# A change to a kernel

A Trainium2 kernel in raw Bass. Each change is traced through the code before it is run; then its result is given, and at the end why.

## The inputs

The reference program's inputs, by name, type and shape:

~~~text
L0_attn_x: float32 [1, 2048, 128]
L0_attn_Wq: float32 [128, 128]
L0_attn_bq: float32 [128]
L0_attn_Wk: float32 [128, 128]
L0_attn_Wv: float32 [128, 128]
L0_attn_bv: float32 [128]
L0_attn_Wo: float32 [128, 128]
L0_attn_bo: float32 [128]
L0_attn_lna_w: float32 [128]
L0_attn_lnb_w: float32 [128]
L0_attn_lnc_w: float32 [8]
L0_attn_lnd_w: float32 [8]
L0_attn_lq_w: float32 [8, 8]
L0_attn_lq_b: float32 [8]
L0_attn_lk_w: float32 [8, 8]
L0_attn_lk_b: float32 [8]
L0_attn_lv_w: float32 [8, 8]
L0_attn_lv_b: float32 [8]
L0_attn_threshold: float32 []
L0_attn_temp_base: float32 []
L0_attn_factor: float32 []
L0_ffn_router_w: float32 [8, 128]
L0_ffn_w_fc: float32 [8, 128, 512]
L0_ffn_b_fc: float32 [8, 512]
L0_ffn_w_proj: float32 [8, 512, 128]
L0_ffn_b_proj: float32 [8, 128]
L0_c: float32 [1, 128]
L0_wmod: float32 [128, 768]
L1_attn_W_in: float32 [64, 128]
L1_attn_W_out: float32 [128, 64]
L1_attn_log_decay: float32 [32]
L1_attn_frequencies: float32 [32]
L1_ffn_Wr: float32 [128, 8]
L1_ffn_br: float32 [8]
L1_ffn_ln_g: float32 [128]
L1_ffn_ln_b: float32 [128]
L1_ffn_W1: float32 [8, 128, 512]
L1_ffn_b1: float32 [8, 512]
L1_ffn_W2: float32 [8, 512, 128]
L1_ffn_b2: float32 [8, 128]
L1_c: float32 [1, 128]
L1_wmod: float32 [128, 768]
~~~

## The kernel

This version passes the check below. Parts that the changes do not touch are left out, as marked.

~~~python
from contextlib import ExitStack
import numpy as np
import concourse.bass as bass
from concourse import mybir
F32 = mybir.dt.float32
BF16 = mybir.dt.bfloat16
I32 = mybir.dt.int32
U32 = mybir.dt.uint32
ALU = mybir.AluOpType
ACT = mybir.ActivationFunctionType
AX = mybir.AxisListType
P = 128
D = 128
N = 2048
NT = N // P
# ... lines 16 to 27 left out
NA = -(-WINDOWS[2] // P)
# ... lines 29 to 43 left out
GROUPS = {"far": (NA, NT, 2), "near": (0, NA, 2), "all": (0, NT, 1)}
# ... lines 45 to 49 left out
CHUNKS = {"far": [(a, min(a + 4, NT)) for a in range(NA, NT, 4)], "near": [(0, NA)],
          "all": [(a, a + 4) for a in range(0, NT, 4)]}
ARRIVAL = CHUNKS["far"] + CHUNKS["near"]
# ... lines 53 to 76 left out
def build_adaln(nc, A, out, rows0, rows1, back):
    ctx = ExitStack()
    with ctx:
# ... lines 80 to 82 left out
        def sem(name):
            if name not in sems:
                sems[name] = ctx.enter_context(nc.semaphore(name))
            return sems[name]
        token_rows = sb("token_rows", [P, NT, ROW1])
        xn = token_rows[:, :, 0:D]
        x = token_rows[:, :, D + 1:2 * D + 1]
        place_of = token_rows[:, :, IDX].bitcast(I32)
# ... lines 91 to 104 left out
        before = sb("before", [P, P], BF16)
# ... lines 106 to 226 left out
            return ap.rearrange("(a n) -> a n", a=1)
        x_tiles = A["L0_attn_x"].rearrange("a (j p) c -> p (a j) c", p=P)
        out_rows = out.rearrange("a n c -> (a n) c")
        NTILE = {0: T0, 1: T1}
        NTH = {"far": 1, "near": 2, "all": 3}
        QUADS = {"far": 0, "near": -(-(NT - NA) // 4)}
        ROWS = {0: rows0, 1: rows1}
        TURN_BANK = {"far": 3, "near": 2}
        LOGIT_AT = {"far": (5, 0), "near": (3, 0)}
        COUNT_AT = {"far": ((7, 0), (7, 256)), "near": ((2, 0), (3, 256)), "all": ((3, 0), (4, 0))}
        def tiles_before(l):
            return T0 if l else 0
        def earlier(l, r):
            return len(range(r, T0, RING)) if l else 0
        WIDTH = {0: ROW0, 1: ROW1}
        def h_bank(l, t):
            return t % 2 if l == 0 and isinstance(t, int) and t < PRO[0] else None
        def load_experts(eng, l):
            names = (("L0_ffn_w_fc", "L0_ffn_w_proj", "L0_ffn_b_proj"), ("L1_ffn_W1", "L1_ffn_W2", "L1_ffn_b2"))[l]
            eng.dma_start(w_in[:], A[names[0]].rearrange("e c h -> c e h")).then_inc(sem(f"ld_experts{l}"), 16)
            eng.dma_start(w_out[:], A[names[1]].rearrange("e (b p) c -> p (e b) c", p=P)).then_inc(sem(f"ld_experts{l}"), 16)
            eng.dma_start(b_out[:], A[names[2]].partition_broadcast(P)).then_inc(sem(f"ld_experts{l}"), 16)
        def clear_rows(eng, l):
            flat = ROWS[l].rearrange("(p r) c -> p (r c)", p=P)
            left, at = flat.shape[1], 0
            while left:
                n = min(left, 4 * ROW0)
                eng.dma_start(flat[:, at:at + n], blank[:, 0:n // ROW0, :].rearrange("p r c -> p (r c)")).then_inc(sem(f"cleared{l}"), 16)
                at, left = at + n, left - n
        def clears(l):
            return -(-NTILE[l] * WIDTH[l] // (4 * ROW0))
        @block.sync
        def _(sp):
            load(sp, x[:, 0:NA, :], x_tiles[:, 0:NA, :], "x_attn")
            for r, a in ((ROW_C0, A["L0_c"]), (ROW_C1, A["L1_c"]), (ROW_BQ, col(A["L0_attn_bq"])),
                         (ROW_BV, col(A["L0_attn_bv"])), (ROW_LNA, col(A["L0_attn_lna_w"])),
                         (ROW_LNB, col(A["L0_attn_lnb_w"])), (ROW_G, col(A["L1_ffn_ln_g"])),
                         (ROW_B, col(A["L1_ffn_ln_b"]))):
                load(sp, rows[r:r + 1, :], a, "rows")
            load(sp, rows[ROW_ROUTER:NROW, :], A["L0_ffn_router_w"], "rows")
            load(sp, wmod[:, 0, :], A["L0_wmod"], "wmod0")
            for k, w in enumerate(("Wq", "Wk", "Wv", "Wo")):
                load(sp, wnat[:, k, :], A["L0_attn_" + w], "wnat")
            for k, name in enumerate(("lq_b", "lk_b", "lv_b", "lnc_w", "lnd_w")):
                load(sp, small[:, k, :], A["L0_attn_" + name].partition_broadcast(P), "small")
            for f in range(4):
                load(sp, fcol[f * NF:(f + 1) * NF, 0:1], A["L1_attn_frequencies"].rearrange("(n a) -> n a", a=1), "recur")
                load(sp, fcol[f * NF:(f + 1) * NF, 1:2], A["L1_attn_log_decay"].rearrange("(n a) -> n a", a=1), "recur")
            for f, r in enumerate((0, 1, 1, 0)):
                load(sp, win_n[f * NF:(f + 1) * NF, :], A["L1_attn_W_in"][r * NF:(r + 1) * NF, :], "recur")
            load(sp, wo_s[:], A["L1_attn_W_out"], "recur")
            load(sp, wrl[:], A["L1_ffn_Wr"], "recur")
            for l, name in enumerate(("L0_ffn_b_fc", "L1_ffn_b1")):
                load(sp, b_inr[:, l, :], A[name].rearrange("e (b p) -> (e b) p", p=P), "recur")
            load(sp, wmod[:, 1, :], A["L1_wmod"], "wmod1")
            load(sp, x[:, NA:NT, :], x_tiles[:, NA:NT, :], "x_rest")
            sp.wait_ge(sem("blank_set"), 1)
            clear_rows(sp, 0)
            clear_rows(sp, 1)
            load_experts(sp, 0)
            def sorted_tiles(l):
                T = NTILE[l]
                src = ROWS[l].rearrange("(t p) c -> p t c", p=P)
                def load_tile(k, c):
                    sp.dma_start(xs[:, c % RING, :], src[:, bass.ds(RING * k + c, 1), 0:D]).then_inc(
                        sem(f"xs_loaded{c % RING}"), 16)
                def load_rest(k, c):
                    n = (2, REST)[l]
                    sp.dma_start(rest[c % RING][:, 0:n], src[:, bass.ds(RING * k + c, 1), D:D + n]).then_inc(
                        sem(f"rest_loaded{c % RING}"), 16)
                def step(k, c):
                    sp.wait_ge(sem("xs_used"), RING * k + (c + 1) + tiles_before(l))
                    load_tile(k, c + RING)
                def next_rest(k, c):
                    sp.wait_ge(sem(f"ys_sent{c % RING}"), 16 * (k + (c // RING + 1 + earlier(l, c % RING))))
                    load_rest(k + 1, c)
                def rounds(lo, hi, at):
                    with sp.Fori(lo, hi) as k:
                        for c in range(at, at + RING):
                            step(k, c)
                            next_rest(k - 1, c)
                def wait_scattered(g):
                    lo, hi, experts = GROUPS[g]
                    sp.wait_ge(sem("scattered_" + g), 16 * (hi - lo) * experts)
                def wait_sent(tiles):
                    for r in range(RING):
                        sp.wait_ge(sem(f"ys_sent{r}"), 16 * len(range(r, tiles, RING)))
                def load_back(q):
                    lo, hi = ARRIVAL[q]
                    for k, y in enumerate((y0, y1)):
                        sp.dma_start(y[:, lo:hi, :], back[k * N + lo * P:k * N + hi * P, :].rearrange("(j p) c -> p j c", p=P)
                                     ).then_inc(sem(f"back_loaded{q}"), 16)
                wait_scattered(("far", "all")[l])
                for c in range(RING):
                    load_tile(0, c)
                for c in range(RING):
                    load_rest(0, c)
                for c in range(RING):
                    step(0, c)
                if l == 0:
                    at = TFULL % RING
                    for t in range(RING, RING + at):
                        step(0, t)
                        next_rest(0, t - RING)
                    turn = TFULL // RING - 1
                    rounds(1, turn, at)
                    wait_scattered("near")
                    whole = (T - RING - at) // RING
                    rounds(turn, whole, at)
                else:
                    at, whole = 0, (T - RING) // RING
                    rounds(1, whole, 0)
                for t in range(RING * whole + at, T):
                    if t + RING < T:
                        step(0, t)
                    next_rest(0, t - RING)
                    if l == 0 and t == TMIXED + RING - 1:
                        wait_sent(TMIXED)
                        for q in range(len(CHUNKS["far"])):
                            load_back(q)
                if l == 0:
                    wait_sent(T)
                    load_back(len(CHUNKS["far"]))
                    load_experts(sp, 1)
            sorted_tiles(0)
            sorted_tiles(1)
        @block.gpsimd
        def _(pool):
            pool.memset(ident[:], 0.0).then_inc(sem("p_fill"), 1)
            pool.memset(pick[:], 0.0).then_inc(sem("p_fill"), 1)
            pool.memset(pick4[:], 0.0).then_inc(sem("p_fill"), 1)
            pool.memset(blockm[:], 1.0).then_inc(sem("p_fill"), 1)
            pool.memset(block4[:], 1.0).then_inc(sem("p_fill"), 1)
            pool.memset(omap[:], 0.0).then_inc(sem("p_fill"), 1)
            pool.memset(ones[:], 1.0).then_inc(sem("p_fill"), 1)
            pool.wait_ge(sem("p_fill"), 7)
            pool.affine_select(out=ident[:], in_=ident[:], compare_op=ALU.not_equal, fill=1.0, base=0,
                               pattern=[[-1, P]], channel_multiplier=1).then_inc(sem("ident_set"), 1)
            pool.affine_select(out=pick[:], in_=pick[:], compare_op=ALU.not_equal, fill=1.0, base=0,
                               pattern=[[0, HEADS], [-1, HD]], channel_multiplier=1).then_inc(sem("pick_set"), 1)
            pool.affine_select(out=pick4[:], in_=pick4[:], compare_op=ALU.not_equal, fill=1.0, base=0,
                               pattern=[[0, 4], [-1, OROW]], channel_multiplier=1).then_inc(sem("pick_set"), 1)
            pool.affine_select(out=blockm[:], in_=blockm[:], compare_op=ALU.is_ge, fill=0.0, base=0,
                               pattern=[[-HD, HEADS], [0, HD]], channel_multiplier=1).then_inc(sem("p_block"), 1)
            pool.affine_select(out=block4[:], in_=block4[:], compare_op=ALU.is_ge, fill=0.0, base=0,
                               pattern=[[-OROW, 4], [0, HD]], channel_multiplier=1).then_inc(sem("p_block"), 1)
            pool.wait_ge(sem("p_block"), 2)
            pool.affine_select(out=blockm[:], in_=blockm[:], compare_op=ALU.is_ge, fill=0.0, base=HD - 1,
                               pattern=[[HD, HEADS], [0, HD]], channel_multiplier=-1).then_inc(sem("block_set"), 1)
            pool.affine_select(out=block4[:], in_=block4[:], compare_op=ALU.is_ge, fill=0.0, base=OROW - 1,
                               pattern=[[OROW, 4], [0, HD]], channel_multiplier=-1).then_inc(sem("block_set"), 1)
            pool.affine_select(out=omap[:, :, 0:HD + 1], in_=omap[:, :, 0:HD + 1], compare_op=ALU.not_equal, fill=1.0, base=0,
                               pattern=[[-OROW, 4], [-1, HD + 1]], channel_multiplier=1).then_inc(sem("block_set"), 1)
            pool.memset(stack[:].bitcast(F32), 0.0).then_inc(sem("stack_clear"), 1)
            pool.wait_ge(sem("stack_clear"), 1)
            pool.memset(stack[:, :, 1:2], -1.0).then_inc(sem("stack_clear"), 1)
            pool.memset(vpx[:], 1.0).then_inc(sem("stack_clear"), 1)
            pool.memset(blank[:], 0.0).then_inc(sem("stack_clear"), 1)
            pool.wait_ge(sem("stack_clear"), 4)
            pool.memset(blank[:].bitcast(I32)[:, :, IDX], NOWHERE).then_inc(sem("blank_set"), 1)
            pool.memset(att[0][:], 0.0).then_inc(sem("state_set"), 1)
            pool.memset(cw[:, 0:1], float(W0)).then_inc(sem("state_set"), 1)
            pool.memset(flags[:], 0.0).then_inc(sem("state_set"), 1)
            pool.memset(mx[:], 0.0).then_inc(sem("max_free"), 2)
            pool.wait_ge(sem("cols_set"), 1)
            pool.tensor_scalar(bias_b[:, 0, :], ones[:], cols[:, ROW_BQ:ROW_BQ + 1], None, ALU.mult).then_inc(sem("bias_set"), 1)
            pool.tensor_scalar(bias_b[:, 1, :], ones[:], cols[:, ROW_BV:ROW_BV + 1], None, ALU.mult).then_inc(sem("bias_set"), 1)
            for k, name in enumerate(("threshold", "factor", "temp_base")):
                load(pool, scal[:, k:k + 1], A["L0_attn_" + name].partition_broadcast(P), "temps")
            load(pool, bo_row[:], A["L0_attn_bo"].partition_broadcast(P), "scalars")
            load(pool, br_row[:], A["L1_ffn_br"].partition_broadcast(P), "scalars")
            exact = dict(allow_small_or_imprecise_dtypes=True)
            pool.iota(kidx[:], pattern=[[1, NATT]], base=0, channel_multiplier=0, **exact).then_inc(sem("kidx_set"), 1)
            pool.iota(ridx[:], pattern=[[P, NA]], base=0, channel_multiplier=1, **exact).then_inc(sem("kidx_set"), 1)
            for g in GROUPS:
                pool.memset(keep[g][:], 1.0).then_inc(sem("p_fill"), 1)
            pool.wait_ge(sem("p_fill"), 7 + len(GROUPS))
            pool.affine_select(out=before[:], in_=ones[:], compare_op=ALU.is_gt, fill=0.0, base=0,
                               pattern=[[1, P]], channel_multiplier=-1).then_inc(sem("tables_set"), 1)
            for g, (lo, hi, _) in GROUPS.items():
                pool.affine_select(out=keep[g][:], in_=keep[g][:], compare_op=ALU.is_gt, fill=0.0, base=0,
                                   pattern=[[0, NE], [1, hi - lo]], channel_multiplier=0).then_inc(sem("tables_set"), 1)
            pool.iota(e_rank[:], pattern=[[-1, NE]], base=NE, channel_multiplier=0, **exact).then_inc(sem("tables_set"), 1)
            pool.iota(step128[:], pattern=[[P, NT]], base=0, channel_multiplier=0, **exact).then_inc(sem("tables_set"), 1)
            pool.memset(bound_w[:], 1.0).then_inc(sem("tables_set"), 1)
            pool.memset(token_rows[:, :, GATE + 1:ROW1], 0.0).then_inc(sem("places_set"), 1)
            def set_places(lo, hi, base):
                pool.iota(place_of[:, lo:hi], pattern=[[P, hi - lo]], base=base + lo * P, channel_multiplier=1
                          ).then_inc(sem("places_set"), 1)
            set_places(0, NT, 0)
            pool.iota(tidx[:], pattern=[[1, TMAX]], base=0, channel_multiplier=0, **exact).then_inc(sem("tables_set"), 1)
            for m in range(NPOW):
                ins = pool.memset(pow2[:, m:m + 1], float(1 << m))
            ins.then_inc(sem("tables_set"), 1)
            steps = [0]
            def then(ins):
                steps[0] += 1
                ins.then_inc(sem("p_step"), 1)
                pool.wait_ge(sem("p_step"), steps[0])
            pool.wait_ge(sem("kidx_set"), 2)
            pool.tensor_scalar(rowm[:], ridx[:], float(W0), None, ALU.is_lt).then_inc(sem("state_set"), 1)
            pool.wait_ge(sem("ld_temps"), 16 * 3)
            then(pool.tensor_copy(tsc[:, 0:1], scal[:, 2:3]))
            for k in (1, 2):
                then(pool.tensor_scalar(tsc[:, k:k + 1], tsc[:, k - 1:k], 0.005, None, ALU.add))
            then(pool.tensor_scalar(tsc[:, 3:6], tsc[:, 0:3], 0.0, None, ALU.is_gt))
            then(pool.tensor_scalar(tsc[:, 0:3], tsc[:, 0:3], 1e-30, -1.0, ALU.max, ALU.add))
            then(pool.tensor_tensor(tsc[:, 0:3], tsc[:, 0:3], tsc[:, 3:6], ALU.mult))
            then(pool.tensor_scalar(tsc[:, 0:3], tsc[:, 0:3], 1.0, None, ALU.add))
            pool.tensor_scalar(tsc[:, 3:6], tsc[:, 0:3], float(HD * LN_EPS), None, ALU.mult).then_inc(sem("state_set"), 1)
            def ready_to_send(g, l):
                pool.wait_ge(sem("slots_" + g), 1)
                pool.wait_ge(sem("rows_" + g), len(CHUNKS[g]) if l else 1)
                if l:
                    pool.wait_ge(sem("gates_all"), 1)
                pool.wait_ge(sem(f"cleared{l}"), 16 * clears(l))
            def send_row(g, l, k, j):
                pool.indirect_dma_start(ROWS[l], bass.IndirectOffsetOnAxis(ap=posu[:, k, j:j + 1], axis=0),
                                        token_rows[:, j, 0:WIDTH[l]], None).then_inc(sem("scattered_" + g), 16)
            def send_tile(l, t):
                r = t % RING
                n = t // RING + 1 + earlier(l, r)
                where, rows_ = ((back, 2 * N), (out_rows, N))[l]
                pool.wait_ge(sem(f"rest_loaded{r}"), 16 * n)
                pool.wait_ge(sem(("ys_biased", "ys_ready")[l]), t + 1)
                pool.indirect_dma_start(where, bass.IndirectOffsetOnAxis(ap=target[r], axis=0),
                                        ys[:, r, :], None, bounds_check=rows_ - 1, oob_is_err=False
                                        ).then_inc(sem(f"ys_sent{r}"), 16)
            H = P // 2
            pool.wait_ge(sem("ld_recur"), 16 * 16)
            pool.wait_ge(sem("tables_set"), 6 + len(GROUPS))
            pool.wait_ge(sem("state_set"), 5)
            pool.wait_ge(sem("places_set"), 2)
            then(pool.memset(bound_w[:, NE - 1:2 * NE:NE], float(1 - NE)))
            then(pool.tensor_scalar(win_n[96:128, :], win_n[96:128, :], -1.0, None, ALU.mult))
            wr, wi = wo_s[:, 0:NF], wo_s[:, NF:2 * NF]
            for a, parts in enumerate((((wr, 1.0), (wi, 1.0), (wi, 1.0), (wr, -1.0)),
                                       ((wi, 1.0), (wr, -1.0), (wr, -1.0), (wi, -1.0)))):
                for q, (src, sign) in enumerate(parts):
                    ins = pool.tensor_scalar(wo_n[:, a, q * NF:(q + 1) * NF], src, sign, None, ALU.mult)
            ins.then_inc(sem("recur_rows"), 1)
            then(pool.tensor_scalar(ph[:, 0, 0:1], fcol[:, 0:1], float(np.float32(0.1)), None, ALU.mult))
            then(pool.tensor_scalar(ph[:, 1, :], pow2[:], ph[:, 0, 0:1], None, ALU.mult))
            then(pool.tensor_scalar(ph[:, 2, :], ph[:, 1, :], float(1 / TWO_PI), ROUNDER, ALU.mult, ALU.add))
            then(pool.tensor_scalar(ph[:, 2, :], ph[:, 2, :], -ROUNDER, None, ALU.add))
            for part in (TP1, TP2, TP3):
                then(pool.tensor_scalar(ph[:, 4, :], ph[:, 2, :], -part, None, ALU.mult))
                then(pool.tensor_tensor(ph[:, 3, :], ph[:, 1 if part == TP1 else 3, :], ph[:, 4, :], ALU.add))
            lim = 3.1415925
            then(pool.tensor_scalar(ph[:, 4, :], ph[:, 3, :], lim, -lim, ALU.min, ALU.max))
            then(pool.tensor_scalar(ph[:, 5, :], ph[:, 4, :], 0.0, 2.0, ALU.max, ALU.mult))
            then(pool.tensor_tensor(ph[:, 5, :], ph[:, 5, :], ph[:, 4, :], ALU.subtract))
            pool.tensor_scalar(ph[:, 5, :], ph[:, 5, :], -1.0, float(np.pi / 2), ALU.mult, ALU.add).then_inc(sem("angles"), 1)
            pool.wait_ge(sem("mod_made"), 2)
            pool.memset(oT, 0.0).then_inc(sem("oT_clear"), 1)
            pool.wait_ge(sem("oT_clear"), 1)
            then(pool.memset(rotx[0:H, 0:1], 1.0))
            then(pool.memset(rotx[H:P, 0:1], 0.0))
            then(pool.memset(roty[0:H, 0:1], 0.0))
            then(pool.memset(roty[H:P, 0:1], -1.0))
            pool.wait_ge(sem("ks_act"), 4)
            for k, p0 in enumerate((0, STK)):
                pool.memset(ks[p0:p0 + 1, :, WINDOWS[1]:NATT], MASKED).then_inc(sem("ks_masked"), 1)
                pool.wait_ge(sem("ks_masked"), k + 1)
            pool.wait_ge(sem("sines"), 1)
            c_, s_, cc, ss, t_ = ph[:, 7, :], ph[:, 6, :], turn[:, 2, :], turn[:, 3, :], turn[:, 4, :]
            then(pool.tensor_tensor(cc, c_, c_, ALU.mult))
            then(pool.tensor_tensor(ss, s_, s_, ALU.mult))
            then(pool.tensor_tensor(t_, cc, ss, ALU.add))
            then(pool.tensor_scalar(t_, t_, -0.5, 1.5, ALU.mult, ALU.add))
            then(pool.tensor_tensor(turn[:, 0, :], c_, t_, ALU.mult))
            then(pool.tensor_tensor(turn[:, 1, :], s_, t_, ALU.mult))
            for m in range(NPOW - 2):
                if m == NPOW - 4:
                    pool.wait_ge(sem("q_stack"), 2)
                L = 1 << m
                c, sn = turn[:, 0, m:m + 1], turn[:, 1, m:m + 1]
                X, Y, tc, ts = rotx[:, 0:L], roty[:, 0:L], tmp_c[:, 0:L], tmp_s[:, 0:L]
                pool.tensor_scalar(tc, X, c, None, ALU.mult)
                then(pool.tensor_scalar(ts, Y, sn, None, ALU.mult))
                then(pool.tensor_tensor(rotx[:, L:2 * L], tc, ts, ALU.subtract))
                pool.tensor_scalar(tc, X, sn, None, ALU.mult)
                then(pool.tensor_scalar(ts, Y, c, None, ALU.mult))
                ins = pool.tensor_tensor(roty[:, L:2 * L], tc, ts, ALU.add)
                if m < NPOW - 3:
                    then(ins)
            ins.then_inc(sem("rotations"), 1)
            ready_to_send("far", 0)
            sent = 0
            for k in range(2):
                if k:
                    pool.wait_ge(sem("scattered_far"), 16 * sent)
# ... lines 519 to 526 stand in the diff
                send_tile(0, t)
            ready_to_send("near", 0)
            for k in range(2):
                if k:
                    pool.wait_ge(sem("scattered_near"), 16 * NA)
                    set_places(0, NA, N)
                    pool.wait_ge(sem("places_set"), 4)
                for j in range(NA):
                    send_row("near", 0, k, j)
                send_tile(0, NEAR_AT + k)
            for t in range(NEAR_AT + 2, T0):
                send_tile(0, t)
            pool.wait_ge(sem("scattered_near"), 16 * 2 * NA)
            set_places(0, NT, 0)
            pool.wait_ge(sem("places_set"), 5)
            ready_to_send("all", 1)
            for j in range(NT):
                send_row("all", 1, 0, j)
            for t in range(T1):
                send_tile(1, t)
            for r in range(RING):
                pool.wait_ge(sem(f"ys_sent{r}"), 16 * (len(range(r, T0, RING)) + len(range(r, T1, RING))))
        @block.scalar
        def _(act):
            for k, name in enumerate(("lq_w", "lk_w", "lv_w")):
                load(act, ln[k * HD:(k + 1) * HD, :], A["L0_attn_" + name], "lmaps")
            act.wait_ge(sem("t_cols"), 1)
            act.copy(cols[:], ps[:, 0, 0:NROW]).then_inc(sem("cols_set"), 1)
            act.wait_ge(sem("cols_set"), 1)
            act.activation(silu[:, 0, :], cols[:, 0:2], ACT.Exp, scale=-1.0).then_inc(sem("silu_exp"), 1)
            act.wait_ge(sem("w_mapped"), 1)
            for k, r in enumerate((ROW_LNA, ROW_LNB, ROW_LNB)):
                act.activation(wT[:, k, :], ps[:, 1, k * D:(k + 1) * D], ACT.Identity, scale=cols[:, r:r + 1]).then_inc(sem("wT_set"), 1)
            act.copy(wT[:, 3, :], ps[:, 1, 3 * D:4 * D]).then_inc(sem("wT_set"), 1)
            m0 = modrow[0][:].rearrange("p a c -> p (a c)")
            act.wait_ge(sem("mod_made"), 1)
            act.copy(m0[:, 256:768], ps[:, 4, :]).then_inc(sem("mod_read"), 1)
            act.copy(modcol[0][:], ps[:, 5, 0:6]).then_inc(sem("mod_read"), 1)
            act.wait_ge(sem("n2"), 1)
            act.copy(m0[:, 0:256], ps[:, 3, 0:256]).then_inc(sem("mod_read"), 1)
            act.wait_ge(sem("queries"), 1)
            act.activation(att_d[:], qp[:].rearrange("p g o -> p (g o)"), ACT.Square).then_inc(sem("squared"), 1)
            act.wait_ge(sem("mod_made"), 2)
            mr_f = modrow[1][:].rearrange("p a c -> p (a c)")
            act.copy(mr_f[:, 0:512], ps[:, 1, :]).then_inc(sem("late_read"), 1)
            act.copy(mr_f[:, 512:768], ps[:, 2, 0:256]).then_inc(sem("late_read"), 1)
            act.copy(modcol[1][:], ps[:, 3, 0:6]).then_inc(sem("late_read"), 1)
            act.wait_ge(sem("t_recur"), 1)
            for k, t in enumerate((winT, wox, woy)):
                act.copy(t[:], ps[:, 0, k * D:(k + 1) * D]).then_inc(sem("late_read"), 1)
            act.copy(b_in[:].rearrange("p l e b -> p (l e b)"), ps[:, 0, 3 * D:3 * D + 2 * NE * NB]).then_inc(sem("late_read"), 1)
            def turned(g, bank, n):
                return psb[:, bank, 0:2 * NATT].rearrange("p (a n) -> p a n", a=2)[:, :, 0:n]
            for g in range(4):
                act.wait_ge(sem("kstackT"), g + 1)
                act.copy(ks[:, 2 * g:2 * g + 2, :], turned(g, g, NATT)).then_inc(sem("ks_act"), 1)
            def stack_copy(it, step):
                g, n = step % 4, -(-WINDOWS[it] // P) * P
                act.wait_ge(sem("stackT"), 8 * it + step + 1)
                act.copy(qs[:, 2 * g:2 * g + 2, 0:n], turned(g, 6 + g % 2, n)).then_inc(sem("qs_act"), 1)
            def softmax_exp(it):
                nj, nw = -(-WINDOWS[it] // P), WINDOWS[it]
                def exps(lo, hi):
                    for h in range(lo, hi):
                        b = h % 2
                        if h >= NPROBS:
                            act.wait_ge(sem("weighed"), 4 * it + (h - NPROBS) // 4 + 1)
                        act.wait_ge(sem("st_ready"), HEADS * it + h + 1)
                        act.activation(probs[h % NPROBS][:, 0:nj, 0:nw], ps[:, 3 * b:3 * b + nj, 0:nw], ACT.Exp
                                       ).then_inc(sem("probs_ready"), 1)
                def take(g):
                    act.wait_ge(sem("weighed"), 4 * it + g + 1)
                    act.wait_ge(sem("oT_clear"), 1)
                    act.copy(oT[:, g, 0:nw], ps[:, 6 + g % 2, 0:nw]).then_inc(sem("o_taken"), 1)
                exps(0, 2)
                stack_copy(it, 7)
                exps(2, 8)
                take(0)
                exps(8, 12)
                take(1)
                exps(12, 16)
# ... lines 608 to 626 left out
            for it in range(3):
                if it == 1:
                    router_rows("far")
                    act.wait_ge(sem("hT_used"), 4)
                    act.copy(lg[:, NA:NT, :], ps[:, LOGIT_AT["far"][0], 0:(NT - NA) * NE].rearrange("p (j e) -> p j e", e=NE)
# ... lines 632 to 638 left out
                if it == 2:
                    gap_exp("far")
# ... lines 641 to 647 left out
            def experts(l):
# ... lines 649 to 681 left out
            experts(0)
# ... lines 683 to 694 left out
            nfar = len(CHUNKS["far"])
# ... lines 696 to 720 left out
            experts(1)
        @block.tensor
        def _(pe):
# ... lines 724 to 787 left out
            def attend(it):
# ... lines 789 to 872 left out
                for g in range(3):
# ... lines 874 to 879 left out
                    if it == 1 and g == 0:
                        count("far")
# ... lines 882 to 894 left out
            def router_far():
                lo, hi, _ = GROUPS["far"]
                pe.wait_ge(sem("rows_far"), 1)
                steps = -(-(hi - lo) // 4)
                def turn(q):
                    if q >= 2:
                        pe.wait_ge(sem("hT"), q - 1)
                    for j in range(4 * q, min(4 * q + 4, hi - lo)):
                        mm = pe.transpose(ps[:, TURN_BANK["far"] + q % 2, (j % 4) * P:(j % 4 + 1) * P], xn[:, lo + j, :], ident[:])
                    mm.then_inc(sem("turned"), 1)
                turn(0)
                for q in range(steps):
# ... lines 907 to 909 left out
                    for j in range(4 * q, min(4 * q + 4, hi - lo)):
                        mm = pe.matmul(ps[:, LOGIT_AT["far"][0], j * NE:(j + 1) * NE], hTr[:, q % 2, (j % 4) * P:(j % 4 + 1) * P],
# ... lines 912 to 949 left out
            def experts(l):
# ... lines 951 to 983 left out
                pe.wait_ge(sem("slots_" + ("far", "all")[l]), 1)
# ... lines 985 to 1020 left out
            experts(0)
# ... lines 1022 to 1034 left out
            nfar = len(CHUNKS["far"])
# ... lines 1036 to 1059 left out
            experts(1)
        @block.vector
        def _(v):
# ... lines 1063 to 1215 left out
            def read_logits(g):
                lo, hi, experts = GROUPS[g]
                n = hi - lo
                pl = ps[:, LOGIT_AT["near"][0] if experts == 2 else 2, 0:n * NE].rearrange("p (j e) -> p j e", e=NE)
                if experts == 2:
# ... lines 1221 to 1225 left out
            def choose(g):
                lo, hi, experts = GROUPS[g]
                n = hi - lo
                s = slice(lo, hi)
                if g == "far":
# ... lines 1231 to 1233 left out
                if experts == 2:
# ... lines 1235 to 1241 left out
            def read_counts(g):
                lo, hi, experts = GROUPS[g]
# ... lines 1244 to 1249 left out
            def row_sizes(g):
                lo, hi, experts = GROUPS[g]
# ... lines 1252 to 1260 left out
            def plan_far():
                n, inc, tot, cmp_t = row_sizes("far")
# ... lines 1263 to 1297 left out
            def place(g):
                lo, hi, experts = GROUPS[g]
                n = hi - lo
                s = slice(lo, hi)
                if experts == 2:
# ... lines 1303 to 1310 left out
                for k in range(experts):
# ... lines 1312 to 1314 left out
                    if k < experts - 1:
# ... lines 1316 to 1325 left out
            def gates(g):
                lo, hi, experts = GROUPS[g]
                s = slice(lo, hi)
                if experts == 2:
# ... lines 1330 to 1333 left out
                else:
                    v.wait_ge(sem("lg_exp"), 1)
                    then(v.tensor_reduce(posf[:], lg2[:], AX.X, ALU.add))
                    signal(v.reciprocal(token_rows[:, :, GATE], posf[:]), "gates_all", 1)
# ... lines 1338 to 1398 left out
            def attend(it, r=None):
# ... lines 1400 to 1440 left out
                if it == 1:
                    choose("far")
# ... lines 1443 to 1448 left out
                    read_counts("far")
                    plan_far()
                    place("far")
# ... lines 1452 to 1466 left out
                gates("far")
# ... lines 1468 to 1493 left out
            def experts(l):
# ... lines 1495 to 1578 left out
            experts(0)
            gates("near")
            nfar = len(CHUNKS["far"])
# ... lines 1582 to 1623 left out
            experts(1)
# ... lines 1625 to 1642 left out
~~~

## The check

Each version is built for the chip and then run in the instruction-level simulator with its race detector on. The run must end, and the outputs must be finite and agree with the reference within bounds. A version can fail by a data race, a semaphore race, a deadlock, NaN or inf, wrong values, a read of memory that it has not written, or a refusal by the build. The simulator fills memory that was never written with NaN and refuses most reads of bytes that still belong to an earlier tile.

## Change 1, to the kernel above

~~~diff
--- before.py
+++ after.py
@@ -519,8 +519,8 @@
                     set_places(NA, NT, N)
                     pool.wait_ge(sem("places_set"), 3)
                 for j in range(NA, NT):
-                    if j > NA:
-                        pool.wait_ge(sem("scattered_far"), 16 * sent)
+                    if j > NA + 1:
+                        pool.wait_ge(sem("scattered_far"), 16 * (sent - 1))
                     send_row("far", 0, k, j)
                     sent += 1
             for t in range(NEAR_AT):
~~~

### Trace

1. Inventory. The single hunk sits in the far send loop on the gpsimd queue. The guard goes from `j > NA` to `j > NA + 1`, and the waited value from `16 * sent` to `16 * (sent - 1)`. It touches the semaphore `scattered_far`, the scatters reading `token_rows[:, j, 0:WIDTH[0]]` and `posu[:, k, j]`, and the DRAM destination `rows0`. No shape, bank, tag or operand changes.

2. Trip counts. `NT` is 2048 / 128 = 16. The `WINDOWS` line is left out, but `ps[:, 3 * b:3 * b + nj]` with b in {0, 1} fits three banks per buffer, so NA is taken as 3 for the arithmetic. Each pass then sends j = 3..15, which is 13 rows, and two passes make 26.

3. Old loop, pass k = 0. At j = 3 there is no wait, and sent becomes 1. At j = 4 the wait is 16, at j = 5 it is 32, and at j = 15 it is 192 with 12 issued. Each wait equals everything issued so far, so exactly one set of increments can satisfy it.

4. New loop, k = 0. At j = 3 and j = 4 there is no wait, so scatters 1 and 2 are both outstanding. At j = 5, sent = 2 and the wait is 16, while up to 32 increments are in flight. At j = 10, sent = 7 and the wait is 96, with 112 issued. At j = 15, sent = 12 and the wait is 176, with 192 issued.

5. New loop, k = 1. The untouched `pool.wait_ge(sem("scattered_far"), 16 * sent)` waits 208 with 13 issued, which is complete. At j = 3 and j = 4 there is no wait. At j = 5, sent = 15 and the wait is 224 with 240 issued. The last is j = 15: sent = 25, wait 384, 400 issued. The final total is 416.

6. Question: does the wait of 16 at j = 5 mean that scatter 1 landed? Both scatters increment `scattered_far`. The Trainium skill's DMA page says that each of the 16 engines posts its own +1 as its share lands, and that with two DMAs in flight on one semaphore, early completions of the later one can fill the count for the earlier one. Sharing the gpsimd queue gives no completion order. For instance, 10 increments from scatter 1 and 6 from scatter 2 reach 16 with scatter 1 unfinished. Different increments can therefore meet this wait, and the same holds at every later trip from j = 5 on.

7. Could something else order scatter 2 behind scatter 1? `ready_to_send("far", 0)` runs once before the loop. Between `send_row` calls at j = 3 and j = 4 no instruction stands other than the next send. `send_tile` comes only after the loop. The overlap is open in the printed lines.

8. Comparison with the near loop: it issues NA rows with no wait between them, then waits `16 * NA`, the whole outstanding amount (48 for NA = 3). At the end it waits `16 * 2 * NA`. Those values can be reached only by every increment, so that overlap differs in kind from the partial wait in step 6.

9. Question: are bytes harmed by the overlap? `set_places(NA, NT, N)` rewrites the far places only after the full 208, so pass 0 sources are stable. Different j read different slices of `token_rows` and `posu`. Destination rows come from `place`, whose lines are left out; near scatters already overlap one another on the same `rows0`, with only their own indices to separate them. No new conflicting bytes appear.

10. Question: does a later consumer see an incomplete far scatter? `wait_scattered("far")` on sync waits 16 * 13 * 2 = 416, the full total. The later `set_places(0, NT, 0)` lacks a direct far wait, but `send_tile` before it waits `rest_loaded`, whose DMA sync issues after that 416. The tail stays covered.

11. Hang check: every new threshold is lower than the amount issued before it (16 of 32, 384 of 400), so each is reachable. The total number of increments stays 416. No deadlock arises.

12. Weighing. Data flow looks intact, since the altered wait only paces the queue and every consumer uses full totals. The wait itself is ambiguous: two scatters in flight share one semaphore and a partial count is awaited, first at j = NA + 2 of pass 0, whatever values the indices hold. With a race detector on, this should be reported as a semaphore race before any output is compared. The remaining doubt is whether the detector treats scatters of one queue as finishing in order, or ignores a wait on which no data depends.

Verdict before the run: it fails with a semaphore race (chance of passing: 17 in 100).

### Result

The version failed with a semaphore race.

~~~text
SemaphoreRace: Pool (I-756) waits for semaphore $112 scattered_far >= 16, which can be met by Pool (I-750) (incremented it to 16) and also by Pool (I-753) (incremented it to 32): on hardware the wait may pass after either.
~~~

## Trying a fix

Step 6 found it. I-750 and I-753 match the first two far scatters, and I-756 the wait for `scattered_far >= 16` at `j = NA + 2`. A repair must allow two scatters outstanding but wait only for all increments issued so far on the semaphore it waits for; pairing them keeps one semaphore and its totals.

~~~diff
--- before.py
+++ after.py
@@ -520,6 +520,6 @@
                     pool.wait_ge(sem("places_set"), 3)
                 for j in range(NA, NT):
-                    if j > NA + 1:
-                        pool.wait_ge(sem("scattered_far"), 16 * (sent - 1))
+                    if j > NA and (j - NA) % 2 == 0:
+                        pool.wait_ge(sem("scattered_far"), 16 * sent)
                     send_row("far", 0, k, j)
                     sent += 1
~~~

Each wait now asks for every increment issued before it: 32, 64 and so on in the first pass, then the full pass, then that total plus 32. Later scatters are issued behind the wait, so none can fill its count. Every threshold is reachable and the final total is unchanged. The remaining risk is that the detector objects to two far scatters writing `rows0` unordered, but the near loop already overlaps its own scatters and passes. Chance of passing: 93 in 100.

The patched version passed the check.

The run confirms that pairing the scatters clears the reported race and that no other fault shows in the check; it was not run on a chip. The patch cures the fault, since each wait now asks for all that was issued. It gives up part of the overlap: at each pair's end the queue waits for both scatters before the next is sent.

## Why change 1 failed

The rule comes from the Trainium skill's DMA page: 16 engines each post a +1, so with two DMAs in flight on one semaphore, the later one can fill the earlier one's count. Before the change, each in-loop wait asked for `16 * sent`, everything issued so far.

On a chip the faulty wait really can pass early, but in the printed lines it only paces the queue. The `set_places` between the far passes and sync's loads wait for full totals, and the last `set_places` comes after the full far total through `rest_loaded`, so wrong data is unlikely (not run). The lines that fix the destination rows are left out.

The trace in hindsight. The forecast was right, and by the real cause: step 6 decided it. The sums of steps 4 and 5 hold for `NA` = 3, a guess from bank spacing, since the `WINDOWS` line is left out; the finding does not depend on it. Step 9 rested in part on the left-out `place` lines. The failing run settles step 12's doubt: the detector does not take scatters of one queue as finishing in order, and it reports a wait used only for pacing. The patched version passed with two far scatters still free to overlap, so the partial wait was the fault and not the overlap, as steps 8 and 9 had argued.

To carry over. When a change lets one more DMA stay in flight behind a counted wait, check that the awaited value equals everything issued so far on that semaphore. If it is less, every increment that it does not count must be ordered after those that it counts. One queue does not give that order. Where nothing else does, either wait for the whole count at fewer places or give each outstanding DMA its own semaphore.
